# A change to a kernel

A Trainium2 kernel in raw Bass. Each change is traced through the code before it is run; then its result is given, and at the end why.

## The inputs

From the reference program:

~~~python
kernel_name = 'mk_gnn_preln_d2_gnn_r8_d6ea26'
~~~

The reference program's inputs, by name, type and shape:

~~~text
x: float32 [12500, 96]
src: int32 [400000]
dst: int32 [400000]
edge_attr_32: float32 [400000, 32]
edge_weight: float32 [400000]
L0_gnn_mW1: float32 [128, 96]
L0_gnn_mb1: float32 [96]
L0_gnn_mW2: float32 [96, 96]
L0_gnn_mb2: float32 [96]
L0_gnn_gW1: float32 [128, 96]
L0_gnn_gb1: float32 [96]
L0_gnn_gW2: float32 [96, 1]
L0_gnn_gb2: float32 [1]
L0_gnn_uW1: float32 [192, 96]
L0_gnn_ub1: float32 [96]
L0_gnn_uW2: float32 [96, 96]
L0_gnn_ub2: float32 [96]
L0_gnn_ln_g: float32 [96]
L0_gnn_ln_b: float32 [96]
L1_gnn_W0: float32 [96, 96]
L1_gnn_b0: float32 [96]
L1_gnn_W1: float32 [96, 96]
L1_gnn_b1: float32 [96]
L1_gnn_Wr0: float32 [96, 96]
L1_gnn_br0: float32 [96]
L1_gnn_Wr1: float32 [96, 96]
L1_gnn_br1: float32 [96]
~~~

## The kernel

This version passes the check below. Parts that the changes do not touch are left out, as marked.

~~~python
import contextlib
import concourse.bass as bass
import concourse.mybir as mybir
from concourse.alu_op_type import AluOpType as ALU
F32 = mybir.dt.float32
I32 = mybir.dt.int32
ACT = mybir.ActivationFunctionType
AX = mybir.AxisListType
N = 12500
E = 400000
D = 96
ED = 32
P = 128
EPS = 1e-5
TILES_PER_CHUNK = 7
CHUNK = P * TILES_PER_CHUNK
CHUNKS = -(-N // CHUNK)
NODES = CHUNKS * CHUNK
CF = TILES_PER_CHUNK * D
QUAD = 4
GROUP = 8
QUADS_PER_ITER = 4
GROUPS_PER_ITER = 2
TILES_PER_ITER = QUAD * QUADS_PER_ITER
ITERS = -(-E // (P * TILES_PER_ITER))
QUADS = ITERS * QUADS_PER_ITER
GROUPS = ITERS * GROUPS_PER_ITER
TILES = ITERS * TILES_PER_ITER
EDGES = TILES * P
WINDOW = 64
WINDOW_LOG2 = 6
ACC = NODES + WINDOW
GATE_ROW = D
DEG_ROW = D + 1
ACC_ROWS = D + 2
H2 = 2 * D
GB = GROUPS // 4
WEIGHT_LOADS = 18
SETUP_STEPS = 21
POOL_CONSTANTS = 11
MIX_STEPS = 6
PAD_TILES = (EDGES - E) // P
PAD_GROUPS = -(-(EDGES - E) // (P * GROUP))
QUAD_SPARED = [min(QUAD - 1, max(0, PAD_TILES - QUAD * s)) for s in range(QUADS_PER_ITER)]
GROUP_SPARED = [min(GROUP - 1, max(0, PAD_TILES - GROUP * b)) for b in range(GROUPS_PER_ITER)]
MIX_SPAN = (ITERS - 2) // CHUNKS
MIX_AT = (0, 4, 8, MIX_SPAN)
HALF = CHUNK // 2
UPD_ROWS = D + 3
def after(engine, semaphore, value):
    if not (isinstance(value, int) and value <= 0):
        engine.wait_ge(semaphore, value)
class Steps:
    def __init__(self, engine, semaphore, base):
        self.engine, self.semaphore, self.base, self.n = engine, semaphore, base, 0
    def did(self, instruction):
        self.n += 1
        return instruction.then_inc(self.semaphore, 1)
    def wait(self):
        self.engine.wait_ge(self.semaphore, self.base + self.n)
LN_CENTRE = 3
LN_STATS = 6
FIRST_READ = 4
FIRST_STEPS = FIRST_READ + 3
SRC_COPIES = 6
DEG_STEPS = 4
SECOND_X1 = 3
SECOND_CENTRED = SECOND_X1 + LN_CENTRE
SECOND_STEPS = SECOND_CENTRED + 2
COMB_READ = 1
COMB_STEPS = 2
def build(nc, io):
    ctx = contextlib.ExitStack()
    with ctx:
        def sb(name, shape, dt=F32):
            return ctx.enter_context(nc.sbuf_tensor(name, shape, dt))
        def ps(name, columns):
            return ctx.enter_context(nc.psum_tensor(name, [P, columns], F32))
        def sem(name):
            return ctx.enter_context(nc.semaphore(name))
        def dram(name, shape):
            return nc.dram_tensor(name, shape, F32).ap()
# ... lines 83 to 92 left out
        feat = sb("feat", [P, NODES])
# ... lines 94 to 100 left out
        ident = sb("ident", [P, P])
# ... lines 102 to 124 left out
        buf_h = [sb(f"buf_h{p}", [P, CHUNK]) for p in range(2)]
        buf_b = [sb(f"buf_b{p}", [P, CHUNK]) for p in range(2)]
        t_c = sb("t_c", [P, CHUNK])
        m_c = sb("m_c", [P, CF])
        hid_all = sb("hid", [P, QUADS_PER_ITER * QUAD * H2])
        s_c = [sb("s_c0", [P, TILES_PER_CHUNK * H2])[:, :],
               hid_all[:, 0:TILES_PER_CHUNK * H2]]
        h_t = [sb(f"h_t{p}", [D + 1, CHUNK]) for p in range(2)]
        st = sb("st", [P, 12, TILES_PER_CHUNK])
        rstd = sb("rstd", [P, 3, TILES_PER_CHUNK])
        neg_half = sb("neg_half", [P, TILES_PER_CHUNK])
        h_c = [b[:, 0:CF] for b in buf_h]
        q_c = [buf_b[1][:, 0:CF], sb("buf_q", [P, CF])[:, :]]
        u_t = buf_b[0][0:UPD_ROWS, :]
        hc_c = [t_c[:, 0:CF], q_c[1]]
        centred_c = [b[:, 0:CF] for b in buf_b]
        scale_c = [b[0:D, :] for b in buf_h]
        add_c = [b[0:D, :] for b in buf_b]
        dinv_c, mix_c = scale_c[1], add_c[1]
        tab_c = s_c[0][:, 0:CF]
        src_ids = [sb(f"src_ids{b}", [P, GROUP], I32) for b in range(GROUPS_PER_ITER)]
        attr = [sb(f"attr{b}", [ED, GROUP * P]) for b in range(GROUPS_PER_ITER)]
        hid = [hid_all[:, QUAD * H2 * s:QUAD * H2 * (s + 1)].rearrange("p (t f) -> p t f", f=H2)
               for s in range(QUADS_PER_ITER)]
        prod = sb("prod", [P, QUAD, D])
        logit = [sb(f"logit{b}", [P, QUAD]) for b in range(2)]
        gate_t = [sb(f"gate_t{b}", [P, QUAD]) for b in range(2)]
        msg = [sb(f"msg{b}", [P, QUAD, ACC_ROWS]) for b in range(2)]
        hot = [sb(f"hot{b}", [P, QUAD, WINDOW]) for b in range(2)]
        hid_flat = [hid_all[:, QUAD * H2 * s:QUAD * H2 * (s + 1)] for s in range(QUADS_PER_ITER)]
        conv_g = [h.rearrange("p (t f) -> p t f", f=D) for h in hid_flat[0:2]]
        conv_s = [h[:, 0:GROUP * WINDOW].rearrange("p (t f) -> p t f", f=WINDOW) for h in hid_flat[2:4]]
        dst_f = feat[:, 0:TILES]
        dst_i = dst_f.bitcast(I32)
        lim = feat[:, TILES:TILES + 2 * GROUPS].rearrange("p (m g) -> p m g", m=2)
        iota_i = sb("iota_i", [P, WINDOW], I32)
        lim_g = sb("lim_g", [GB, 8, 4])
# ... lines 162 to 167 left out
        sg = [ps("sg0", 512), ps("sg1", 512)]
# ... lines 169 to 173 left out
        table_ps = [px[:, 0:4 * D], const[:, WINDOW + D:WINDOW + 4 * D]]
# ... lines 175 to 210 left out
        s_round = [sem(f"round{p}_open") for p in range(3)]
# ... lines 212 to 235 left out
        cb = [{k: sem(f"comb{l}_{k}") for k in ("in0", "in1", "steps", "kept")} for l in range(2)]
        s_x1_in = [sem(f"x1_in{p}") for p in range(2)]
        s_out_t = sem("out_transposed")
        s_final = sem("out_steps")
        s_out = sem("out_stored")
        block = ctx.enter_context(nc.Block())
        def tiles(ap, f=D):
            return ap.rearrange("p (k f) -> p k f", f=f)
        def per_node(ap):
            return ap.unsqueeze(2).to_broadcast([P, TILES_PER_CHUNK, D])
        def per_feature(ap, k=TILES_PER_CHUNK):
            return ap.unsqueeze(1).to_broadcast([P, k, D])
        def chunk(t, c):
            return t[bass.ds(c, 1), :, :].rearrange("o p f -> (o p) f")
        def columns(t, c, rows):
            return t[0:rows, bass.ds(c * CHUNK, CHUNK)]
        def half_columns(t, c, i, rows):
            return t[0:rows, bass.ds(c * CHUNK + i * HALF, HALF)]
        def by_tile(ap):
            return ap.rearrange("r (p k) -> r k p", k=TILES_PER_CHUNK)
        def tile_cols(t, k, rows):
            return t[0:rows, k * P:(k + 1) * P]
        def node_cols(t, k, rows):
            return by_tile(t[0:rows, :])[:, k, :]
        def halves(ap):
            return ap[0:D, :].rearrange("r (b n) -> r b n", b=2)[:, :, 0:HALF]
        def split(ap):
            return ap.rearrange("r (b n) -> r b n", b=2)
        def table_slot(k):
            if k < 4:
                return pb[:, 512 * (k // 2) + H2 * (k % 2):512 * (k // 2) + H2 * (k % 2 + 1)]
            return sg[(k - 4) // 2][:, H2 * (k % 2):H2 * (k % 2 + 1)]
        TABLE_SLOTS = [(pb[:, 0:2 * H2], 0, 2), (pb[:, 512:512 + 2 * H2], 2, 2),
                       (sg[0][:, 0:2 * H2], 4, 2), (sg[1][:, 0:H2], 6, 1)]
        NODE_SLOTS = [(0, 4), (4, 3)]
        def node_slot(banks, k, f=D):
            return banks[k // 4][:, f * (k % 4):f * (k % 4 + 1)]
        def over_chunks(eng, body):
            for c in (0, 1):
                body(c, c, 0)
            with eng.Fori(1, CHUNKS // 2 - 1) as pair:
                c = eng.snap(pair * 2)
                body(c, 0, pair)
                body(c + 1, 1, pair)
            for c in (CHUNKS - 2, CHUNKS - 1):
                body(c, c % 2, c // 2)
        def is_at(c, *chunks):
            return isinstance(c, int) and c in chunks
        def wait_apart(eng, semaphore, value):
            eng.wait_ge(semaphore, value)
            if not isinstance(value, int):
                eng.sem_inc(s_passed, 1)
        def load_rounds(eng):
            return eng.value_load(rounds_i[0:1, 0:1], min_val=1, max_val=N // WINDOW + 1)
        def gathered(it, unit, spared):
            return it * (16 * unit) + 16 * (unit - spared)
        def gathers_back(pool, semaphores, unit, spared, s_round):
            pool.inc_swdge_sem(semaphores, [gathered(ITERS - 1, unit, less) for less in spared], mode="sub")
            pool.sem_inc(s_round, 1)
        def edge_pass(eng, rounds, iteration, round_end=None, mix=None, round_start=None):
            with eng.Fori(0, rounds) as r:
                n0 = eng.snap(r * ITERS)
                if round_start:
                    round_start(r)
                iteration(0, n0, True, False)
                if mix:
                    with eng.Fori(0, CHUNKS) as c:
                        done = eng.snap(r * CHUNKS + c)
                        i0 = eng.snap(c * MIX_SPAN + 1)
                        for i, part in enumerate(mix):
                            if part:
                                part(c, done)
                            if i + 1 < len(mix):
                                with eng.Fori(MIX_AT[i], MIX_AT[i + 1]) as j:
                                    iteration(i0 + j, n0 + i0 + j, False, False)
                with eng.Fori(CHUNKS * MIX_SPAN + 1 if mix else 1, ITERS - 1) as it:
                    iteration(it, n0 + it, False, False)
                iteration(ITERS - 1, n0 + (ITERS - 1), False, True)
                if round_end:
                    round_end(r)
        def transposes(src):
            for k in range(TILES_PER_CHUNK):
                last = nc.tensor.transpose(pa[0:D, 512 * (k // 4) + P * (k % 4):512 * (k // 4) + P * (k % 4 + 1)],
                                           src[:, k * D:(k + 1) * D], ident[:, :])
            return last
        @block.sync
        def _(sp):
# ... lines 323 to 333 left out
            def table(c, p):
                sp.wait_ge(s_src_ev, SRC_COPIES * c + SRC_COPIES)
                sp.dma_start(chunk(src_table, c), s_c[p][:, :]).then_inc(s_table_out[p], 16)
                sp.dma_start(chunk(h_src, c), hc_c[p]).then_inc(s_h_out[p], 16)
            def source(c, p, pair):
                if not is_at(c, CHUNKS - 2, CHUNKS - 1):
                    sp.wait_ge(s_src, LN_STATS * c + LN_CENTRE)
                    sp.dma_start(x_c[p][:, :], chunk(io["x"], c + 2)).then_inc(s_x_in[p], 16)
                if not is_at(c, 0, 1):
                    table(c - 2, p)
            over_chunks(sp, source)
            table(CHUNKS - 2, CHUNKS % 2)
            def load_update(c, p):
                sp.dma_start(h_c[p], chunk(h_src, c)).then_inc(s_up_in[p], 16)
                sp.dma_start(x_c[p][:, :], chunk(io["x"], c)).then_inc(s_up_in[p], 16)
# ... lines 349 to 357 left out
            def edges(it, n, first, last):
                for b in range(GROUPS_PER_ITER):
                    if not first:
                        for s in (2 * b, 2 * b + 1):
                            wait_apart(sp, s_gath[s], gathered(it - 1, QUAD, QUAD_SPARED[s]))
                    sp.dma_start(src_ids[b][:, :], chunk(io["src"], it * 2 + b)).then_inc(s_ids[b], 16)
                    if not first:
                        sp.wait_ge(s_attr_mm, QUADS_PER_ITER * (n - 1) + 2 * b + 2)
                    sp.dma_start(attr[b][:, :], chunk(io["attr"], it * 2 + b)).then_inc(s_attr[b], 16)
            edge_pass(sp, rounds, edges, round_start=lambda r: wait_apart(sp, s_round[0], r + 1))
            def store_table(c, l):
                sp.wait_ge(tb[l]["scaled"], 2 * c + 2)
                sp.dma_start(chunk(conv_table[l], c), tab_c).then_inc(tb[l]["out"], 16)
            def update(c, p, pair):
                sp.wait_ge(s_second, SECOND_STEPS * c + SECOND_X1)
                sp.dma_start(chunk(x1_keep, c), x_c[p][:, :]).then_inc(s_x1_out, 16)
                if not is_at(c, CHUNKS - 2, CHUNKS - 1):
                    sp.wait_ge(s_second, SECOND_STEPS * c + SECOND_CENTRED)
                    sp.wait_ge(s_x1_out, 16 * c + 16)
                    load_update(c + 2, p)
                if not is_at(c, 0):
                    store_table(c - 1, 0)
# ... lines 380 to 385 left out
            for l in range(2):
                def conv_edges(it, n, first, last, s=cv[l]):
                    for b in range(GROUPS_PER_ITER):
                        if not first:
                            sp.wait_ge(s[f"gath{b}"], gathered(it - 1, GROUP, GROUP_SPARED[b]))
                        sp.dma_start(src_ids[b][:, :], chunk(io["src"], it * 2 + b)).then_inc(s[f"ids{b}"], 16)
                def load_dinv(c, done, s=mx[l]):
                    sp.wait_ge(s_dinv_out, 16)
                    wait_apart(sp, s["done"], done + 1)
                    row = dinv_rows[bass.ds(c, 1), :, :].rearrange("o p k -> o (p k)")
                    sp.dma_start(dinv_c, row.partition_broadcast(D)).then_inc(s["dinv_in"], 16)
                def store_mix(c, done, s=mx[l], l=l):
                    wait_apart(sp, s["done"], done + 2)
                    sp.dma_start(chunk(mix_scale[l], c), scale_c[0]).then_inc(s["out"], 16)
                    sp.dma_start(chunk(mix_add[l], c), add_c[0]).then_inc(s["out"], 16)
                def conv_end(r, l=l):
                    wait_apart(sp, mx[l]["out"], r * (32 * CHUNKS) + (32 * CHUNKS + 32))
                def load_x1(c, p):
                    sp.dma_start(x_c[p][:, :], chunk(x1_keep, c)).then_inc(s_x1_in[p], 16)
                if l == 1:
                    for p in range(2):
                        load_x1(p, p)
                sp.sem_inc(mx[l]["done"], 1)
                sp.sem_inc(mx[l]["out"], 32)
                edge_pass(sp, rounds, conv_edges, conv_end, mix=(load_dinv, None, None, store_mix),
                          round_start=lambda r, l=l: wait_apart(sp, s_round[l + 1], r + 1))
                def load_mix(c, p, s=cb[l], l=l):
                    sp.dma_start(scale_c[p], chunk(mix_scale[l], c)).then_inc(s[f"in{p}"], 16)
                    sp.dma_start(add_c[p], chunk(mix_add[l], c)).then_inc(s[f"in{p}"], 16)
                def store_out(c):
                    sp.wait_ge(s_final, 2 * c + 2)
                    sp.dma_start(chunk(io["out"], c), tab_c).then_inc(s_out, 16)
                def combine(c, p, pair, l=l):
                    if l == 0:
                        sp.wait_ge(cb[0]["kept"], 2 * c + 2)
                    else:
                        sp.wait_ge(cb[1]["steps"], COMB_STEPS * c + COMB_STEPS)
                    if not is_at(c, CHUNKS - 2, CHUNKS - 1):
                        load_mix(c + 2, p)
                    if not is_at(c, 0):
                        if l == 0:
                            store_table(c - 1, 1)
                        else:
                            store_out(c - 1)
                            if not is_at(c, CHUNKS - 1):
                                load_x1(c + 1, 1 - p)
                for p in range(2):
                    load_mix(p, p)
                over_chunks(sp, combine)
                if l == 0:
                    store_table(CHUNKS - 1, 1)
                else:
                    store_out(CHUNKS - 1)
            sp.wait_ge(s_out, 16 * CHUNKS)
        @block.gpsimd
        def _(pool):
            do = Steps(pool, s_pool_const, 0)
            for fill in (lambda: pool.memset(ident[:, :], 0.0),
                         lambda: pool.affine_select(out=ident[:, :], in_=ident[:, :], compare_op=ALU.not_equal,
                                                    fill=1.0, base=0, pattern=[[-1, P]], channel_multiplier=1),
                         lambda: pool.memset(ones[:, :], 1.0),
                         lambda: pool.iota(iota_i[:, :], pattern=[[1, WINDOW]], base=0, channel_multiplier=0),
                         lambda: pool.memset(h_t[0][D:D + 1, :], 1.0),
                         lambda: pool.memset(h_t[1][D:D + 1, :], 1.0),
                         lambda: pool.memset(hid[0][:, :, :], 0.0),
                         lambda: pool.memset(hid[1][:, :, :], 0.0),
                         lambda: pool.memset(hid[2][:, :, :], 0.0),
                         lambda: pool.memset(zero[:, :], 0.0),
# ... lines 454 to 458 left out
            def inverse_root(i, out):
                return pool.tensor_tensor(rstd[:, out, :], st[:, i, :], neg_half[:, :], ALU.pow)
            def source(c, p, pair):
                pool.wait_ge(s_src, c * LN_STATS + LN_STATS)
                inverse_root(4 * p + 3, p).then_inc(s_src_pow, 1)
# ... lines 464 to 471 left out
            def gather(it, n, first, last):
                for s in range(QUADS_PER_ITER):
                    if s % 2 == 0:
                        wait_apart(pool, s_ids[s // 2], 16 * n + 16)
                    if not first:
                        wait_apart(pool, s_gated, QUADS_PER_ITER * (n - 1) + s + 1)
                    for t in range(QUAD_SPARED[s] if first else 0, QUAD):
                        j = QUAD * (s % 2) + t
                        pool.indirect_dma_start(
                            out=hid[s][:, t, :], out_offset=None, in_=src_rows,
                            in_offset=bass.IndirectOffsetOnAxis(ap=src_ids[s // 2][:, j:j + 1], axis=0),
                        ).then_inc(s_gath[s], 16)
            def gather_end(r):
                wait_apart(pool, s_acc, r * GROUPS + GROUPS)
                gathers_back(pool, s_gath, QUAD, QUAD_SPARED, s_round[0])
            pool.sem_inc(s_round[0], 1)
            edge_pass(pool, rounds, gather, gather_end)
            def x_plus_b(c, p, pair):
                pool.wait_ge(s_up_in[p], 32 * pair + 32)
                pool.tensor_tensor(tiles(x_c[p][:, :]), tiles(x_c[p][:, :]), per_feature(ln_b[:, :]),
                                   ALU.add).then_inc(s_x_b, 1)
            def update(c, p, pair):
                pool.wait_ge(s_first, FIRST_STEPS * c + FIRST_STEPS)
                inverse_root(3, 0).then_inc(s_first_pow, 1)
                pool.wait_ge(s_deg, DEG_STEPS * c + DEG_STEPS)
                inverse_root(4, 2).then_inc(s_deg_pow, 1)
                pool.wait_ge(s_up_u, c + 1)
                pool.tensor_copy(columns(acc, c, D), zero[0:D, :].to_broadcast([D, CHUNK])).then_inc(s_acc0[1], 1)
                pool.wait_ge(s_second, SECOND_STEPS * c + SECOND_STEPS)
                inverse_root(11, 1).then_inc(s_second_pow, 1)
                if not is_at(c, CHUNKS - 1):
                    x_plus_b(c + 1, 1 - p, pair + p)
            x_plus_b(0, 0, 0)
            over_chunks(pool, update)
            for l in range(2):
                pool.wait_ge(tb[l]["out"], 16 * CHUNKS)
                def conv_gather(it, n, first, last, s=cv[l], l=l):
                    for b in range(GROUPS_PER_ITER):
                        wait_apart(pool, s[f"ids{b}"], 16 * n + 16)
                        if not first:
                            wait_apart(pool, s["seg"], GROUPS_PER_ITER * (n - 1) + b + 1)
                        for t in range(GROUP_SPARED[b] if first else 0, GROUP):
                            pool.indirect_dma_start(
                                out=conv_g[b][:, t, :], out_offset=None, in_=conv_rows[l],
                                in_offset=bass.IndirectOffsetOnAxis(ap=src_ids[b][:, t:t + 1], axis=0),
                            ).then_inc(s[f"gath{b}"], 16)
                def conv_end(r, s=cv[l], l=l):
                    wait_apart(pool, s["acc"], r * GROUPS + GROUPS)
                    gathers_back(pool, [s["gath0"], s["gath1"]], GROUP, GROUP_SPARED, s_round[l + 1])
                pool.sem_inc(s_round[l + 1], 1)
                edge_pass(pool, rounds, conv_gather, conv_end)
                if l == 0:
                    with pool.Fori(0, CHUNKS) as c:
                        pool.wait_ge(cb[0]["steps"], COMB_STEPS * c + COMB_READ)
                        pool.tensor_copy(columns(acc, c, D), zero[0:D, :].to_broadcast([D, CHUNK])).then_inc(s_acc0[2], 1)
        @block.tensor
        def _(pe):
# ... lines 529 to 545 left out
            def products(c, p):
                pe.wait_ge(s_src_ht, 4 * c + 2)
                banks = [(table_slot, k, m, D + 1, w_src) for _, k, m in TABLE_SLOTS]
                banks += [(lambda k: node_slot(table_ps, k), k, m, D, centring) for k, m in NODE_SLOTS]
                for i, (slot, k0, m, rows, w) in enumerate(banks):
                    after(pe, s_src_ev, SRC_COPIES * (c - 1) + i + 1)
                    for k in range(k0, k0 + m):
                        last = nc.tensor.matmul(slot(k), tile_cols(h_t[p], k, rows), w[:, :], start=True, stop=True)
                    last.then_inc(s_src_mm, 1)
            def source(c, p, pair):
                pe.wait_ge(s_src_h, c + 1)
                after(pe, s_src_ht, 4 * c)
                transposes(h_c[p]).then_inc(s_src_t, 1)
                if not is_at(c, 0):
                    products(c - 1, 1 - p)
# ... lines 561 to 564 left out
            def attr_product(n, s, free):
                if s % 2 == 0:
                    pe.wait_ge(s_attr[s // 2], 16 * n + 16)
                if free:
                    pe.wait_ge(s_added, QUADS_PER_ITER * n + s - 1)
                for t in range(QUAD):
                    col = P * (QUAD * (s % 2) + t)
                    last = nc.tensor.matmul(
                        attr_ps[s % 2][:, 512 * (t // 2) + H2 * (t % 2):512 * (t // 2) + H2 * (t % 2 + 1)],
                        attr[s // 2][:, col:col + P], w_attr[:, :], start=True, stop=True)
                last.then_inc(s_attr_mm, 1)
            def edges(it, n, first, last):
# ... lines 577 to 579 left out
                for s in range(QUADS_PER_ITER):
# ... lines 581 to 591 left out
                    op.then_inc(s_seg, 1)
            edge_pass(pe, rounds, edges, lambda r: pe.wait_ge(s_acc, r * GROUPS + GROUPS))
            def hidden(c):
                for i in range(2):
                    out = pb[0:D, 512 * i:512 * i + HALF]
                    nc.tensor.matmul(out, upd_top[:, :], half_columns(feat, c, i, D), start=True, stop=False)
                    last = nc.tensor.matmul(out, msg_upd[:, :], half_columns(acc, c, i, D + 1), start=False, stop=True)
                last.then_inc(s_up_u, 1)
            def new_h(c, p):
                pe.wait_ge(s_up_h, c + 1)
                after(pe, s_up_ht, 4 * c)
                transposes(q_c[p]).then_inc(s_up_t, 1)
            def table_rows(c, p, l):
                after(pe, tb[l]["scaled"], 2 * c)
                for k in range(TILES_PER_CHUNK):
                    nodes = tile_cols(h_t[p], k, D) if l == 0 else node_cols(h_t[p], k, D)
                    last = nc.tensor.matmul(node_slot(table_ps, k), nodes, conv_w[l][:, 0:D], start=True, stop=True)
                last.then_inc(tb[l]["mm"], 1)
# ... lines 610 to 629 left out
            for l in range(2):
                if l == 0:
                    pe.wait_ge(s_up_ht, 4 * CHUNKS)
                else:
                    pe.wait_ge(cb[0]["kept"], 2 * CHUNKS)
                def conv_edges(it, n, first, last, s=cv[l]):
                    for b in range(GROUPS_PER_ITER):
                        pe.wait_ge(s[f"gath{b}"], gathered(it, GROUP, GROUP_SPARED[b]))
                        pe.wait_ge(s["weighted"], GROUPS_PER_ITER * n + b + 1)
                        if not first:
                            pe.wait_ge(s["acc"], GROUPS_PER_ITER * (n - 1) + b + 1)
                        for t in range(GROUP):
                            op = nc.tensor.matmul(sg[b][0:D, 0:WINDOW], conv_g[b][:, t, :], conv_s[b][:, t, :],
                                                  start=(t == 0), stop=(t == GROUP - 1))
                        op.then_inc(s["seg"], 1)
                def mix_product(c, bank, w, signal):
                    for i in range(2):
                        last = nc.tensor.matmul(bank[0:D, 512 * i:512 * i + HALF], w, half_columns(feat, c, i, D),
                                                start=True, stop=True)
                    last.then_inc(signal, 1)
                def mix_gate(c, done, l=l):
                    wait_apart(pe, mx[l]["done"], done + 1)
                    mix_product(c, pa, conv_w[l][:, D:H2], mx[l]["gate"])
                def mix_own(c, done, l=l):
                    mix_product(c, pb, conv_w[l][:, 0:D], mx[l]["own"])
                edge_pass(pe, rounds, conv_edges, round_start=lambda r, l=l: pe.wait_ge(s_round[l + 1], r + 1),
                          mix=(mix_gate, mix_own, None, None))
                def combine(c, p, pair, l=l):
                    if l == 0:
                        pe.wait_ge(cb[0]["kept"], 2 * c + 1)
                        table_rows(c, p, 1)
                    else:
                        pe.wait_ge(cb[1]["steps"], COMB_STEPS * c + COMB_STEPS)
                        after(pe, s_final, 2 * c)
                        for k in range(TILES_PER_CHUNK):
                            last = nc.tensor.transpose(node_slot(sg, k), node_cols(h_t[p], k, D), ident[0:D, 0:D])
                        last.then_inc(s_out_t, 1)
                over_chunks(pe, combine)
        @block.scalar
        def _(act):
            act.wait_ge(s_pool_const, POOL_CONSTANTS)
            nc.scalar.activation(act_warm[:, :], ones[:, 0:1], ACT.Gelu).then_inc(s_bias, 1)
            act.wait_ge(s_weights, 16 * WEIGHT_LOADS)
            nc.scalar.activation(gate_b2_half[:, :], gate_b2[:, :], ACT.Copy, scale=0.5).then_inc(s_bias, 1)
            act.wait_ge(s_setup_pe, 1)
# ... lines 675 to 678 left out
            def copy_transposed(c, p, semaphore):
                for k0, k1 in ((0, 4), (4, TILES_PER_CHUNK)):
                    nc.scalar.activation(h_t[p][0:D, P * k0:P * k1], pa[0:D, P * k0:P * k1], ACT.Copy).then_inc(semaphore, 1)
                for k0, k1 in ((0, 4), (4, TILES_PER_CHUNK)):
                    nc.scalar.activation(by_tile(columns(feat, c, D))[:, k0:k1, :],
                                         pa[0:D, P * k0:P * k1].rearrange("r (k p) -> r k p", p=P),
                                         ACT.Copy).then_inc(semaphore, 1)
            def evacuate(c, p, pair):
                after(act, s_table_out[p], 16 * pair)
                after(act, s_h_out[p], 16 * pair)
                copies = [(s_c[p][:, H2 * k:H2 * (k + m)], bank) for bank, k, m in TABLE_SLOTS]
                copies += [(hc_c[p][:, D * k:D * (k + m)], bank) for bank, (k, m) in zip(table_ps, NODE_SLOTS)]
                for i, (out, bank) in enumerate(copies):
                    act.wait_ge(s_src_mm, SRC_COPIES * c + i + 1)
                    nc.scalar.activation(out, bank, ACT.Copy).then_inc(s_src_ev, 1)
            def source(c, p, pair):
                act.wait_ge(s_src_t, c + 1)
                after(act, s_src_mm, SRC_COPIES * (c - 1))
                copy_transposed(c, p, s_src_ht)
                if not is_at(c, 0):
                    evacuate(c - 1, 1 - p, pair - (1 - p))
# ... lines 700 to 704 left out
            def gelu(n, s):
                act.wait_ge(s_added, QUADS_PER_ITER * n + s + 1)
                flat = hid[s][:, :, :].rearrange("p t f -> p (t f)")
                nc.scalar.activation(flat, flat, ACT.Gelu).then_inc(s_gelu, 1)
            def tanh(n, s, free):
                act.wait_ge(s_dotted, QUADS_PER_ITER * n + s + 1)
                if free:
                    act.wait_ge(s_gated, QUADS_PER_ITER * n + s - 1)
                nc.scalar.activation(gate_t[s % 2][:, :], logit[s % 2][:, :], ACT.Tanh,
                                     bias=gate_b2_half[:, 0:1], scale=0.5).then_inc(s_tanh, 1)
            def edges(it, n, first, last):
# ... lines 716 to 719 left out
                for s in range(QUADS_PER_ITER):
# ... lines 721 to 726 left out
                    elif not last:
                        gelu(n + 1, s + 2 - QUADS_PER_ITER)
            edge_pass(act, rounds, edges, lambda r: act.wait_ge(s_acc, r * GROUPS + GROUPS))
            def hidden(c):
                act.wait_ge(s_up_u, c + 1)
                after(act, s_up_mm, c)
                for i in range(2):
                    nc.scalar.activation(u_t[0:D, HALF * i:HALF * (i + 1)], pb[0:D, 512 * i:512 * i + HALF],
                                         ACT.Gelu, bias=upd_b1[:, 0:1]).then_inc(s_up_g, 1)
                nc.scalar.activation(u_t[GATE_ROW:ACC_ROWS, :], acc[GATE_ROW:ACC_ROWS, bass.ds(c * CHUNK, CHUNK)],
                                     ACT.Copy).then_inc(s_up_g, 1)
            def new_h(c, p):
                act.wait_ge(s_up_t, c + 1)
                after(act, tb[0]["mm"], c - 1)
                copy_transposed(c, p, s_up_ht)
            def update(c, p, pair):
                if not is_at(c, CHUNKS - 1):
                    hidden(c + 1)
                if not is_at(c, 0):
                    new_h(c - 1, 1 - p)
                act.wait_ge(s_second, SECOND_STEPS * c + SECOND_CENTRED)
                nc.scalar.activation(m_c[:, :], q_c[p], ACT.Square).then_inc(s_second_sq, 1)
# ... lines 749 to 752 left out
            for l in range(2):
                with act.Fori(0, rounds) as r:
                    with act.Fori(0, CHUNKS) as c:
                        act.wait_ge(mx[l]["gate"], r * CHUNKS + c + 1)
                        nc.scalar.activation(split(mix_c), halves(pa), ACT.Tanh, bias=mix_b_half[l][:, 0:1],
                                             scale=0.5).then_inc(mx[l]["tanh"], 1)
                if l == 0:
                    def keep(c, p, pair):
                        act.wait_ge(cb[0]["steps"], COMB_STEPS * c + COMB_STEPS)
                        after(act, tb[1]["mm"], c - 1)
                        nc.scalar.activation(h_t[p][0:D, :], add_c[p], ACT.Relu).then_inc(cb[0]["kept"], 1)
                        nc.scalar.activation(columns(feat, c, D), add_c[p], ACT.Relu).then_inc(cb[0]["kept"], 1)
                    over_chunks(act, keep)
        @block.vector
        def _(dve):
            v = nc.vector
            def centre(do, src, centred, i):
                do.did(v.tensor_reduce(st[:, i, :], tiles(src), AX.X, ALU.add))
                do.wait()
                do.did(v.tensor_scalar(st[:, i + 1, :], st[:, i, :], -1.0 / D, None, ALU.mult))
                do.wait()
                do.did(v.tensor_tensor(tiles(centred), tiles(src), per_node(st[:, i + 1, :]), ALU.add))
            def spread(do, squares, i):
                do.did(v.tensor_reduce(st[:, i + 2, :], tiles(squares), AX.X, ALU.add))
                do.wait()
                do.did(v.tensor_scalar(st[:, i + 3, :], st[:, i + 2, :], 1.0 / D, EPS, ALU.mult, ALU.add))
            def layer_norm_stats(do, src, centred, squares, i):
                centre(do, src, centred, i)
                do.wait()
                do.did(v.tensor_tensor(squares, centred, centred, ALU.mult))
                do.wait()
                spread(do, squares, i)
            def normed(x, inverse_root):
                return dict(in0=tiles(x), scalar=0.0, in1=per_node(inverse_root), op0=ALU.max, op1=ALU.mult)
# ... lines 787 to 827 left out
            def new_source(c, p):
                dve.wait_ge(s_src_pow, c + 1)
                after(dve, s_src_t, c - 1)
                v.scalar_tensor_tensor(out=tiles(h_c[p]), **normed(centred_c[p], rstd[:, p, :])).then_inc(s_src_h, 1)
            def source(c, p, pair):
                do = Steps(dve, s_src, c * LN_STATS)
                dve.wait_ge(s_x_in[p], 16 * pair + 16)
                after(dve, s_src, c * LN_STATS)
                layer_norm_stats(do, x_c[p][:, :], centred_c[p], m_c[:, :], 4 * p)
                assert do.n == LN_STATS
                if not is_at(c, 0):
                    new_source(c - 1, 1 - p)
            over_chunks(dve, source)
            new_source(CHUNKS - 1, (CHUNKS - 1) % 2)
            def add_window(it, n, g, rows, first, s_sum, sums, s_done):
                start = dve.value_load(base_i[0:1, bass.ds(it * GROUPS_PER_ITER + g, 1)], min_val=0, max_val=NODES)
                window = acc[0:rows, bass.ds(start, WINDOW)]
                if not first:
                    dve.wait_ge(s_done, GROUPS_PER_ITER * n + g)
                dve.wait_ge(s_sum, sums)
                v.tensor_tensor(window, window, sg[g][0:rows, 0:WINDOW], ALU.add).then_inc(s_done, 1)
            def move_windows(do):
                do.did(v.tensor_scalar(rel[:, :], rel[:, :], float(-WINDOW), None, ALU.add))
                do.did(v.tensor_scalar(base_f[:, :], base_f[:, :], float(WINDOW), float(N), ALU.add, ALU.min))
                do.wait()
                do.did(v.tensor_copy(base_i[:, :], base_f[0:1, :]))
                do.wait()
            def windows_back(s_back):
                with dve.Fori(0, rounds) as r:
                    v.tensor_scalar(rel[:, :], rel[:, :], float(WINDOW), None, ALU.add).then_inc(s_back, 1)
                    dve.wait_ge(s_back, r + 1)
                v.tensor_copy(base_f[:, :], first_base[:, :]).then_inc(s_window, 1)
# ... lines 860 to 875 left out
            def dst_quad(it, s):
                return rel[:, bass.ds(it * TILES_PER_ITER + QUAD * s, QUAD)].unsqueeze(2).to_broadcast([P, QUAD, WINDOW])
            def add(it, n, s):
                i = QUADS_PER_ITER * n + s
                dve.wait_ge(s_gath[s], gathered(it, QUAD, QUAD_SPARED[s]))
                dve.wait_ge(s_attr_mm, i + 1)
                pair = hid[s][:, :, :].rearrange("p (b t) f -> p b (t f)", b=2)
                v.tensor_tensor(pair, attr_ps[s % 2][:, :].rearrange("p (b c) -> p b c", b=2)[:, :, 0:2 * H2], pair,
                                ALU.add).then_inc(s_added, 1)
            def dot(n, s, first):
                i = QUADS_PER_ITER * n + s
                dve.wait_ge(s_gelu, i + 1)
                if not first:
                    dve.wait_ge(s_dotted, i)
                v.tensor_tensor(prod[:, :, :], hid[s][:, :, D:H2],
                                gate_w2_ps.unsqueeze(1).to_broadcast([P, QUAD, D]), ALU.mult).then_inc(s_prod, 1)
                dve.wait_ge(s_prod, i + 1)
                v.tensor_reduce(logit[s % 2][:, :], prod[:, :, :], AX.X, ALU.add).then_inc(s_dotted, 1)
# ... lines 894 to 906 left out
            def window_sum(it, n, g, first):
                add_window(it, n, g, ACC_ROWS, first, s_seg, QUADS_PER_ITER * n + 2 * g + 2, s_acc)
# ... lines 909 to 922 left out
                        add(it + 1, n + 1, s + 2 - QUADS_PER_ITER)
                    if s == 0 and not first:
                        window_sum(it - 1, n - 1, 1, False)
                    if s == 2:
                        window_sum(it, n, 0, first)
                if last:
                    window_sum(it, n, 1, False)
            def edges_start(r):
                move_windows(Steps(dve, s_shift, r * 3))
                dve.wait_ge(s_round[0], r + 1)
            edge_pass(dve, rounds, edges, round_start=edges_start)
            def dinv_of(c, k=0, m=TILES_PER_CHUNK):
                return dinv[:, bass.ds(c * TILES_PER_CHUNK + k, m)]
            def scale_table(c, l):
                dve.wait_ge(tb[l]["mm"], c + 1)
                dve.wait_ge(s_dinv, c + 1)
                after(dve, tb[l]["out"], 16 * c)
                for bank, (k, m) in zip(table_ps, NODE_SLOTS):
                    v.tensor_tensor(tiles(tab_c[:, D * k:D * (k + m)]), tiles(bank),
                                    dinv_of(c, k, m).unsqueeze(2).to_broadcast([P, m, D]),
                                    ALU.mult).then_inc(tb[l]["scaled"], 1)
            def first_norm(c, p, pair):
                do = Steps(dve, s_first, FIRST_STEPS * c)
                h, t = tiles(h_c[p]), tiles(t_c[:, 0:CF])
                after(dve, s_first, FIRST_STEPS * c)
                after(dve, s_second, SECOND_STEPS * c)
                dve.wait_ge(s_up_in[p], 32 * pair + 32)
                dve.wait_ge(s_up_mm, c + 1)
# ... lines 951 to 961 left out
            def new_h(c, p):
                dve.wait_ge(s_second_pow, c + 1)
                v.scalar_tensor_tensor(out=tiles(q_c[p]), **normed(q_c[p], rstd[:, 1, :])).then_inc(s_up_h, 1)
                dve.wait_ge(s_deg_pow, c + 1)
                v.tensor_tensor(dinv_of(c), rstd[:, 2, :], st[:, 6, :], ALU.mult).then_inc(s_dinv, 1)
            def degrees(c):
                do = Steps(dve, s_deg, DEG_STEPS * c)
                after(dve, s_dinv, c)
                do.did(v.tensor_scalar(st[:, 6, :], st[:, 5, :], 0.0, None, ALU.is_gt))
                do.wait()
                do.did(v.tensor_tensor(st[:, 5, :], st[:, 5, :], st[:, 6, :], ALU.mult))
                do.did(v.tensor_scalar(st[:, 7, :], st[:, 6, :], -1.0, 1.0, ALU.mult, ALU.add))
                do.wait()
                do.did(v.tensor_tensor(st[:, 4, :], st[:, 7, :], st[:, 5, :], ALU.add))
                assert do.n == DEG_STEPS
# ... lines 977 to 996 left out
            def update(c, p, pair):
                first_norm(c, p, pair)
                if not is_at(c, 0):
                    new_h(c - 1, 1 - p)
                degrees(c)
                second_norm(c, p)
# ... lines 1003 to 1005 left out
            for l in range(2):
                dve.wait_ge(s_acc0[l + 1], CHUNKS)
                def conv_edges(it, n, first, last, s=cv[l]):
                    for b in range(GROUPS_PER_ITER):
                        g = GROUPS_PER_ITER * n + b
# ... lines 1011 to 1026 left out
                def conv_window(it, n, g, first, s):
                    add_window(it, n, g, D, first, s["seg"], GROUPS_PER_ITER * n + g + 1, s["acc"])
                def mix(c, done, s=mx[l], l=l):
                    do = Steps(dve, s["steps"], done * MIX_STEPS)
# ... lines 1031 to 1045 left out
                    do.wait()
                    assert do.n == MIX_STEPS
                    v.tensor_tensor(add, add, h, ALU.add).then_inc(s["done"], 1)
                windows_back(s_back[l])
                dve.wait_ge(s_window, l + 4)
                edge_pass(dve, rounds, conv_edges,
                          mix=(None, None, mix, None),
                          round_start=lambda r, s=cv[l], l=l: (
                              move_windows(Steps(dve, s["shift"], r * 3)),
                              dve.wait_ge(s_round[l + 1], r + 1)))
                def final(c, p, pair):
                    dve.wait_ge(s_out_t, c + 1)
                    dve.wait_ge(s_x1_in[p], 16 * pair + 16)
                    after(dve, s_out, 16 * c)
                    for bank, (k, m) in zip(sg, NODE_SLOTS):
                        cols = slice(D * k, D * (k + m))
                        v.scalar_tensor_tensor(out=tab_c[:, cols], in0=bank[:, 0:D * m], scalar=0.0,
                                               in1=x_c[p][:, cols], op0=ALU.max, op1=ALU.add).then_inc(s_final, 1)
                def combine(c, p, pair, s=cb[l], l=l):
                    do = Steps(dve, s["steps"], COMB_STEPS * c)
                    t, h = t_c[0:D, :], h_t[p][0:D, :]
                    after(dve, s["steps"], COMB_STEPS * c)
                    dve.wait_ge(s[f"in{p}"], 32 * pair + 32)
                    do.did(v.tensor_tensor(t, columns(acc, c, D), scale_c[p], ALU.mult))
                    do.wait()
                    assert do.n == COMB_READ
                    if l == 0:
                        do.did(v.tensor_tensor(add_c[p], t, add_c[p], ALU.add))
                        if not is_at(c, 0):
                            scale_table(c - 1, 1)
                    else:
                        after(dve, s_out_t, c - 1)
                        do.did(v.tensor_tensor(h, t, add_c[p], ALU.add))
                        if not is_at(c, 0):
                            final(c - 1, 1 - p, pair - (1 - p))
                    assert do.n == COMB_STEPS
                over_chunks(dve, combine)
                if l == 0:
                    scale_table(CHUNKS - 1, 1)
                else:
                    final(CHUNKS - 1, (CHUNKS - 1) % 2, (CHUNKS - 1) // 2)
def kernel(x, src, dst, edge_attr_32, edge_weight, **w):
    import numpy as np
    import concourse.bacc as bacc
    from concourse.bass_utils import run_bass_kernel_spmd
    w = {k: np.asarray(v) for k, v in w.items()}
    g, c = (lambda n: w["L0_gnn_" + n]), (lambda n: w["L1_gnn_" + n])
    def padded(a, n, fill, front=False):
        a = np.asarray(a)
        out = np.full((n,) + a.shape[1:], fill, a.dtype)
        out[n - len(a) if front else 0:][:len(a)] = a
        return out
    zeros = np.zeros((1, D), np.float32)
    degree_column = np.zeros((UPD_ROWS, 1), np.float32)
    degree_column[DEG_ROW:] = 1
    row = lambda a: np.ascontiguousarray(a.reshape(1, -1))
    arrays = {
        "x": padded(x, NODES, 0).reshape(CHUNKS, P, CF),
        "src": padded(src, EDGES, 0, True).reshape(GROUPS, GROUP, P).transpose(0, 2, 1),
        "dst": padded(dst, EDGES, N, True).reshape(TILES, P).T,
        "weight": padded(edge_weight, EDGES, 0, True).reshape(TILES, P).T,
        "attr": padded(edge_attr_32, EDGES, 0, True).reshape(GROUPS, GROUP * P, ED).transpose(0, 2, 1),
        "w_src": np.concatenate([np.concatenate([g("mW1")[:D], g("gW1")[:D]], 1),
                                 np.concatenate([row(g("mb1")), row(g("gb1"))], 1)]),
        "w_attr": np.concatenate([g("mW1")[D:], g("gW1")[D:]], 1),
        "msg_w2_t": np.concatenate([g("mW2"), row(g("mb2"))]).T,
        "upd_top": g("uW1")[:D],
        "upd_bottom": g("uW1")[D:],
        "upd_b1": g("ub1").reshape(D, 1),
        "upd_w2": np.concatenate([np.concatenate([g("uW2"), zeros, zeros, row(g("ub2"))]),
                                  degree_column], 1),
        "gate_w2": row(g("gW2")),
        "gate_b2": row(g("gb2")),
        "ln_g": row(g("ln_g")),
        "ln_b": row(g("ln_b")),
    }
    for l in range(2):
        arrays[f"conv_w{l}"] = np.concatenate([c(f"W{l}"), c(f"Wr{l}")], 1)
        arrays[f"conv_b{l}"] = c(f"b{l}").reshape(D, 1)
        arrays[f"mix_b{l}"] = c(f"br{l}").reshape(D, 1)
    nc = bacc.Bacc("TRN2", target_bir_lowering=False, num_devices=1)
    in_map, io = {}, {}
    for name, a in arrays.items():
        a = np.ascontiguousarray(a)
        in_map["in_" + name] = a
        io[name] = nc.dram_tensor("in_" + name, a.shape, mybir.dt.from_np(a.dtype), kind="ExternalInput").ap()
    io["out"] = nc.dram_tensor("out_nodes", [CHUNKS, P, CF], F32, kind="ExternalOutput").ap()
    build(nc, io)
    r = run_bass_kernel_spmd(nc, [in_map], core_ids=[0])
    return r.results[0]["out_nodes"].reshape(NODES, D)[:N]
~~~

## The check

Each version is built for the chip and then run in the instruction-level simulator with its race detector on. The run must end, and the outputs must be finite and agree with the reference within bounds. A version can fail by a data race, a semaphore race, a deadlock, NaN or inf, wrong values, a read of memory that it has not written, or a refusal by the build. The simulator fills memory that was never written with NaN and refuses most reads of bytes that still belong to an earlier tile.

## Change 1, to the kernel above

~~~diff
--- before.py
+++ after.py
@@ -140,6 +140,7 @@
         centred_c = [b[:, 0:CF] for b in buf_b]
         scale_c = [b[0:D, :] for b in buf_h]
         add_c = [b[0:D, :] for b in buf_b]
+        pre_c = [hid_all[0:D, CHUNK * p:CHUNK * (p + 1)] for p in range(2)]
         dinv_c, mix_c = scale_c[1], add_c[1]
         tab_c = s_c[0][:, 0:CF]
         src_ids = [sb(f"src_ids{b}", [P, GROUP], I32) for b in range(GROUPS_PER_ITER)]
@@ -402,9 +403,6 @@
                     wait_apart(sp, mx[l]["out"], r * (32 * CHUNKS) + (32 * CHUNKS + 32))
                 def load_x1(c, p):
                     sp.dma_start(x_c[p][:, :], chunk(x1_keep, c)).then_inc(s_x1_in[p], 16)
-                if l == 1:
-                    for p in range(2):
-                        load_x1(p, p)
                 sp.sem_inc(mx[l]["done"], 1)
                 sp.sem_inc(mx[l]["out"], 32)
                 edge_pass(sp, rounds, conv_edges, conv_end, mix=(load_dinv, None, None, store_mix),
@@ -416,10 +414,7 @@
                     sp.wait_ge(s_final, 2 * c + 2)
                     sp.dma_start(chunk(io["out"], c), tab_c).then_inc(s_out, 16)
                 def combine(c, p, pair, l=l):
-                    if l == 0:
-                        sp.wait_ge(cb[0]["kept"], 2 * c + 2)
-                    else:
-                        sp.wait_ge(cb[1]["steps"], COMB_STEPS * c + COMB_STEPS)
+                    sp.wait_ge(cb[l]["steps"], COMB_STEPS * c + COMB_STEPS)
                     if not is_at(c, CHUNKS - 2, CHUNKS - 1):
                         load_mix(c + 2, p)
                     if not is_at(c, 0):
@@ -431,6 +426,9 @@
                                 load_x1(c + 1, 1 - p)
                 for p in range(2):
                     load_mix(p, p)
+                if l == 1:
+                    for p in range(2):
+                        load_x1(p, p)
                 over_chunks(sp, combine)
                 if l == 0:
                     store_table(CHUNKS - 1, 1)
@@ -760,8 +758,8 @@
                     def keep(c, p, pair):
                         act.wait_ge(cb[0]["steps"], COMB_STEPS * c + COMB_STEPS)
                         after(act, tb[1]["mm"], c - 1)
-                        nc.scalar.activation(h_t[p][0:D, :], add_c[p], ACT.Relu).then_inc(cb[0]["kept"], 1)
-                        nc.scalar.activation(columns(feat, c, D), add_c[p], ACT.Relu).then_inc(cb[0]["kept"], 1)
+                        nc.scalar.activation(h_t[p][0:D, :], pre_c[p], ACT.Relu).then_inc(cb[0]["kept"], 1)
+                        nc.scalar.activation(columns(feat, c, D), pre_c[p], ACT.Relu).then_inc(cb[0]["kept"], 1)
                     over_chunks(act, keep)
         @block.vector
         def _(dve):
@@ -1070,7 +1068,8 @@
                     do.wait()
                     assert do.n == COMB_READ
                     if l == 0:
-                        do.did(v.tensor_tensor(add_c[p], t, add_c[p], ALU.add))
+                        after(dve, s["kept"], 2 * (c - 1))
+                        do.did(v.tensor_tensor(pre_c[p], t, add_c[p], ALU.add))
                         if not is_at(c, 0):
                             scale_table(c - 1, 1)
                     else:
~~~

### Trace

1. Hunks in order.
- New name `pre_c[p] = hid_all[0:D, CHUNK*p:CHUNK*(p+1)]`. It is a view of `hid_all`, with no new space.
- SP: the two early `load_x1(p, p)` calls for l = 1 leave their place before the l = 1 edge pass.
- SP `combine`: the l = 0 wait on `cb[0]["kept"]` 2c+2 becomes `cb[0]["steps"]` 2c+2. The l = 1 wait is unchanged.
- SP: `load_x1(p, p)` returns after the initial `load_mix` pair.
- ACT `keep`: both Relu reads move from `add_c[p]` to `pre_c[p]`.
- DVE `combine`, l = 0: it gains `after(dve, s["kept"], 2*(c-1))`, and the sum goes to `pre_c[p]`.

2. Sizes. CHUNK = 128·7 = 896 and CHUNKS = ceil(12500/896) = 14. `hid_all` has 4·4·192 = 3072 columns. `pre_c[0]` is columns 0–895 and `pre_c[1]` is 896–1791, both in bounds and starting at partition 0. `tensor_tensor` on three SBUF fp32 operands of 96 partitions starting at partition 0 is legal. The same bytes carry `conv_g[0]` (0–767), `conv_g[1]` (768–1535) and `conv_s[0]` (1536–2047). So `pre_c` shares bytes with the gather buffers of both conv passes, and two borders need ordering: entry after pass l = 0 and exit into pass l = 1.

3. Entry. May DVE write `pre_c[0]` at c = 0 while PE still reads `conv_g`, or a gather is still landing? DVE's last action of the pass is `conv_window`, whose `add_window` has `dve.wait_ge(s_sum, sums)` on `s["seg"]` up to the last group. PE increments `seg` on the last matmul of a group, and it waited on `s[f"gath{b}"]` and `s["weighted"]` before that group. Matmuls complete in program order. The landings, the DVE writes of `conv_s` and the PE reads all precede. The middle of `conv_edges` is left out, but these printed waits suffice.

4. Reuse within the combine. At c = 2, p = 0, DVE waits for kept ≥ 2, which is both Relus of chunk 0. At c = 7 it waits for 12, chunk 5 complete. At c = 13 it waits for 24, chunk 11 complete. The previous user of `pre_c[p]` is always finished. For c = 0 and 1 the values are −2 and 0, which `after` skips; no earlier reader exists. `keep` reads after steps 2c+2, which is the increment of the write itself, so the bytes are written before the first read.

5. Could the new wait close a cycle? DVE at c needs `keep(c-2)`. That needs tb[1]["mm"] ≥ c−3, so `table_rows(c-4)`, which needs scaled ≥ 2(c−4), so chunk c−5. DVE ran that in trip c−4. No cycle.

6. SP's earlier reload. `load_mix(c+2, p)` overwrites `scale_c[p]` and `add_c[p]` after steps 2c+2. Step one read `scale_c[p]`; step two read `add_c[p]`, and ACT no longer reads it. Ordered. For l = 1, `dinv_c` and `mix_c` alias `scale_c[1]` and `add_c[1]`. SP passed steps 28 at c = 13, and ACT also waited for steps 28 in `keep(13)`. Ordered.

7. The moved `load_x1`. `final(0)` waits for `s_x1_in[0]` ≥ 16 and `final(1)` for `s_x1_in[1]` ≥ 16, still met by the pair now issued ahead of `over_chunks(sp, combine)`. The later `load_x1(c+1, 1-p)` follows `store_out(c-1)`, whose wait on `s_final` 2c covers `final(c-1)`, the reader of `x_c[1-p]`. The increments per slot are unchanged.

8. The waits that left with `kept` 2c+2 on SP. At c = 13 it held SP until kept = 28, before `store_table(12, 1)` and `store_table(13, 1)`. Hence tb[1]["out"] = 16·14 also implied that ACT's last Relu had finished. Is that still implied by some other path?
PE's `table_rows(13, p, 1)` waits for kept ≥ 2·13+1 = 27. That is only the first Relu, into `h_t[1]`. The second, `nc.scalar.activation(columns(feat, c, D), pre_c[p], ACT.Relu)`, takes kept to 28 and still reads `pre_c[1]`.
The chain onward is: mm 14, then DVE `scale_table(13, 1)` (waits for mm, `s_dinv`, out), scaled 28, SP `store_table(13, 1)`, then out 224. None of these requires 28.

9. Exit on Pool. For l = 1 it does `pool.wait_ge(tb[l]["out"], 16 * CHUNKS)`, then `sem_inc(s_round[2], 1)`, then waits for `ids{b}` ≥ 16. SP loads the ids after `s_round[2]` ≥ 1, plus its own earlier steps waits; none concerns kept. Pool's zeroing loop waits only for `cb[0]["steps"]` 2c+1. At first = True there is no `seg` wait.
ITERS = ceil(400000/2048) = 196 and EDGES = 401408. PAD_TILES = 1408/128 = 11, so GROUP_SPARED = [7, 3]. The first iteration gathers `conv_g[0]` t = 7 (columns 672–767) and `conv_g[1]` t = 3..7, columns 768+288 = 1056 to 1535. Those lie inside `pre_c[1]`, 896–1791, on partitions 0–95.

10. Does another engine close it? PE has `pe.wait_ge(cb[0]["kept"], 2 * CHUNKS)` before its l = 1 pass, but the first gathers wait for nothing PE does there. ACT queues the second Relu behind the first, yet kept 27 is raised by completion of the first alone. The Trainium skill's architecture page says engines run in parallel and synchronize only through semaphores, so the gather's write is unordered with ACT's read of `pre_c[1]`.
The gap in time is long (a matmul, a scale, a store, an id load), so the Relu will normally have ended and values would be right; that is timing, not an order.

11. A second border of the same kind: DVE's `conv_s[0]` in the first l = 1 iteration covers 1536–1791 of `pre_c[1]`. The writing lines of `conv_edges` are left out, so this is not relied on. Chunk 12's `pre_c[0]` is safe: kept ≥ 27 covers both its Relus (25 and 26).

12. Weighing. Entry, reuse, reloads and `x_c` are ordered, and no deadlock or build rule is met. What remains is the last chunk's second Relu reading `pre_c[1]` against the first gathers into `conv_g[1]`, with the ordering wait removed. The fault exists whatever the timing, and the race detector should report it; wrong values are unlikely to come first. The forecast is a data race.

Verdict before the run: it fails with a data race (chance of passing: 10 in 100).

### Result

The version failed with a data race.

~~~text
RaceCondition: Single-core race (core 0)
WRITE(hid) without proper synchronization with prior op READ(hid) which is Activation instruction #1867, but this WRITE is only synchronized with Activation instructions through #1866.
Prior Instruction I-3869 : ACT Activation out=[dt.float32@feat_set+11648:[[12544, 96], [1, 896]]] in=[dt.float32@hid_set+896:[[3072, 96], [1, 896]], 0, 1, 0] func=ActivationFunctionType.Relu  update:S[comb0_kept]++1
Current Instruction I-5676 : DVE TensorTensor wait:S[round2_open]>=R[DVE_tmp_5673] out=[dt.float32@hid_set+1536:[[3072, 128], [1, 512]]] in=[dt.float32@const_set:[[512, 128], [0, 8], [1, 64]], dt.float32@rel_set:[[3136, 128], [1, 8], [0, 64]]] op=AluOpType.is_equal  update:S[conv1_hot]++1
~~~

## Trying a fix

Steps 8 and 11 found it: ACT #1867 is chunk 13's second Relu (`feat_set+11648` = 13·896), reading `pre_c[1]` from `hid_set+896`. DVE I-5676 writes `conv_s[0]` from `hid_set+1536`. Before raising `s_round[2]`, Pool must wait for `kept` 28; that also orders step 9's gathers.

~~~diff
--- before.py
+++ after.py
@@ -523,4 +523,5 @@
                         pool.wait_ge(cb[0]["steps"], COMB_STEPS * c + COMB_READ)
                         pool.tensor_copy(columns(acc, c, D), zero[0:D, :].to_broadcast([D, CHUNK])).then_inc(s_acc0[2], 1)
+                    pool.wait_ge(cb[0]["kept"], 2 * CHUNKS)
         @block.tensor
         def _(pe):
~~~

DVE's `round_start` waits for `s_round[2]`, which Pool now raises only after all 28 Relu increments, so both the `conv_s` write and the gathers follow the last read. `keep(13)` needs steps 28 and mm 12, neither of which waits for Pool's next pass, so no cycle appears. The wait follows the zeroing loop, leaving `s_acc0[2]` alone. A later fault in the moved `load_x1` remains possible, but its counts hold. Chance of passing: 91 in 100.

The patched version passed the check.

The run confirms that the Pool wait removes the reported race, in the simulator only; the patched version was not run on a chip. The patch cures the fault. "Pool must wait" is too strong: an SP wait for `kept` 28 before `store_table(CHUNKS - 1, 1)` would also carry the order. The Pool wait gives up any overlap of the last Relu with SP's first id loads, which also wait for `s_round[2]`.

## Why change 1 failed

The rule, from the Trainium skill's architecture page, is that engines synchronize only through semaphores; a chain carries just the count that it waited for. Before the change the Relus read `add_c[p]`, outside `hid_all`, and SP's wait for `2 * c + 2` would also have carried the last Relu into the chain. A chip has the same missing order; whether DVE ever arrives early there was not tried.

The trace in hindsight. The forecast was right. Step 8 decided it: "None of these requires 28". Step 11 had the reported pair but set it aside because the writing lines are left out; the message settles that doubt. Step 12 named the gathers instead.

Step 9 is false in "Those lie inside `pre_c[1]`, 896–1791": `conv_g[0]` t = 7 is 672–767, inside `pre_c[0]`, whose Relus the count of 27 covers. Only 1056–1535 lie in `pre_c[1]`. Those gathers stood as a second unordered write, not reported; in the patched version the Pool wait comes before them.

Step 3's "DVE's last action of the pass is `conv_window`" rests partly on left-out lines.

To carry over. When an intermediate moves into a buffer that the next phase also writes, find its last reader's final increment, and check that each engine's first write to those bytes in that phase is ordered after that count, directly or through a chain, and not just after an earlier increment of the same semaphore.
